# A change to a kernel

A Trainium2 kernel in raw Bass. Each change is traced through the code before it is run; then its result is given, and at the end why.

## The inputs

From the reference program:

~~~python
kernel_name = 'mk_conv_attn_hybrid_d2_conv_nhwc128_8b78d5'
~~~

The reference program's inputs, by name, type and shape:

~~~text
x: float32 [4, 32, 128, 128]
L0_conv_key_w: float32 [1, 16, 16, 9, 2]
L0_conv_key_skip_w: float32 [1, 16]
L0_conv_key_skip_b: float32 [16]
L0_conv_query_w: float32 [1, 16, 16, 9, 2]
L0_conv_query_skip_w: float32 [1, 16]
L0_conv_query_skip_b: float32 [16]
L0_conv_value_w: float32 [1, 16, 16, 9, 2]
L0_conv_value_skip_w: float32 [1, 16]
L0_conv_value_skip_b: float32 [16]
L0_conv_proj_w: float32 [16, 1, 32, 17, 2]
L0_conv_proj_skip_w: float32 [16, 1]
L0_conv_proj_skip_b: float32 [1]
L0_conv_norm1_g: float32 [1]
L0_conv_norm1_b: float32 [1]
L0_conv_attn_norm_g: float32 [1]
L0_conv_attn_norm_b: float32 [1]
L0_conv_norm2_g: float32 [1]
L0_conv_norm2_b: float32 [1]
L0_conv_mixer_w1: float32 [1, 1, 32, 17, 2]
L0_conv_mixer_skip_w1: float32 [1, 1]
L0_conv_mixer_skip_b1: float32 [1]
L0_conv_mixer_norm_g1: float32 [1]
L0_conv_mixer_norm_b1: float32 [1]
L0_conv_mixer_w2: float32 [1, 1, 32, 17, 2]
L0_conv_mixer_skip_w2: float32 [1, 1]
L0_conv_mixer_skip_b2: float32 [1]
L0_conv_mixer_norm_g2: float32 [1]
L0_conv_mixer_norm_b2: float32 [1]
L0_conv_mixer_out_g: float32 [1]
L0_conv_mixer_out_b: float32 [1]
L1_attn_rotation_params: float32 [16384]
L1_attn_entangle_params: float32 [16384]
L1_attn_Wq: float32 [128, 128]
L1_attn_Wk: float32 [128, 128]
L1_attn_Wv: float32 [128, 128]
L1_ffn_router_w: float32 [128, 8]
L1_ffn_router_b: float32 [8]
L1_ffn_expert_w: float32 [8, 128, 128]
L1_ffn_expert_b: float32 [8, 128]
~~~

## The kernel

This version passes the check below. Parts that the changes do not touch are left out, as marked.

~~~python
from contextlib import ExitStack
import numpy as np
import concourse.bass as bass
from concourse import mybir
F32 = mybir.dt.float32
F32R = mybir.dt.float32r
F16 = mybir.dt.float16
ALU = mybir.AluOpType
ACT = mybir.ActivationFunctionType
AX = mybir.AxisListType
P = 128
NB, NT, NH, NW = 4, 32, 128, 128
NI = NB * NT
# ... lines 14 to 17 left out
FM = 2 * K17
ROWS = 2 * K17
NM = ROWS * K17
MT = [(m, min(P, NM - m)) for m in range(0, NM, P)]
LOWT = 4
HC = 34
GRP = 4
# ... lines 25 to 35 left out
EXPERTS = 8
# ... lines 37 to 41 left out
def tables():
# ... lines 43 to 52 left out
    low = np.zeros((ROWS, K17))
# ... lines 54 to 56 left out
    low[0, 0] = 1
    lowm = np.zeros(P * len(MT))
# ... lines 59 to 75 left out
    parts = [('ident', np.eye(P)), ('tie', on_all(tie)), ('house', house), ('pick', pick), ('dft', dft), ('rows', idft), ('cols', idft * twice),
             ('batch', batch), ('low', lowm.reshape(len(MT), P).T), ('var', on_all(var)),
# ... lines 78 to 88 left out
class Chain:
# ... lines 90 to 95 left out
    def enter(self, it, per):
        self.before, self.per = self.n, per
        self.off = it * per
# ... lines 99 to 102 left out
def reached(eng, sem, value):
    if not (isinstance(value, int) and value <= 0):
        eng.wait_ge(sem, value)
# ... lines 106 to 108 left out
def semaphores(nc, held, stage, names):
    made = {n: nc.alloc_semaphore(f"{stage}_{n}") for n in names.split()}
    held.extend(made.values())
    return Names(made)
def memory(nc, ctx, where):
# ... lines 114 to 130 left out
    m.ps = [m.pair[i // 2][:, i % 2 * 512:i % 2 * 512 + 512] for i in range(8)]
    shared = sb(ctx, "row_stats_and_image_stage", [P, 2 * GRP * NW])
    m.st = shared[:, 0:6 * NI].rearrange("p (t s) -> p t s", s=6)
    with ExitStack() as l0:
# ... lines 135 to 142 left out
        m.rows, m.cols, m.batch, m.low, m.var = tab('rows', FM), tab('cols', FM), tab('batch'), tab('low'), tab('var')
# ... lines 144 to 161 left out
        m.turned = r[:, :]
# ... lines 163 to 169 left out
        m.rowsL = sb(l0, "rows_low", [P, 3, P], F16)[0:3 * FM]
        m.colsH = sb(l0, "cols_high", [P, P], F16)[0:FM]
        m.colsL = sb(l0, "cols_low", [P, P], F16)[0:FM]
        m.unity = sb(l0, "unity", [P, P])[:, :]
        m.ust = shared[:, :].rearrange("p (s t w) -> p s t w", s=2, t=GRP)
        m.tmp = m.modes[:, :, 0:GRP * NW]
    b = m.b[:, :, :].rearrange("p a b -> p (a b)")
    m.half33 = b[:, 0:P * FQ].rearrange("p (t x) -> p t x", t=P)
    m.three = b[:, 0:3 * P].rearrange("p (j h) -> p j h", j=3)[0:3 * FM]
    m.square = m.a[:, :, :].rearrange("p a b -> p (a b)")[:, 0:FM * FM]
    m.spreadc, m.shift, m.row8 = m.turned[:, 1408:1536], m.turned[:, 1536:1664], m.turned[0:1, 1664:1792]
    m.load = b[:, 12804:12804 + 2048].rearrange("p (s t w) -> p s t w", s=4, t=GRP)
    m.prod = b[:, 0:8192].rearrange("p (k h t) -> p k h t", k=4, h=HEADS)
    m.hg = b[:, 8448:8448 + FQ * FQ]
    m.probT = b[:, 8448:10496].rearrange("p (h t) -> p h t", h=HEADS)
    m.probD = b[:, 0:2048].rearrange("p (h t) -> p h t", h=HEADS)
    m.mixD = b[:, 2048:2176]
    m.mixT = b[:, 2176:2304]
    m.mixA = b[:, 2304:2432]
    m.score, m.expo, m.prob = (b[:, 10496 + 512 * i:11008 + 512 * i].rearrange("p (h s) -> p h s", h=HEADS)
                               for i in range(3))
    m.dcq = b[0:1, 12804:13316].rearrange("p (h s) -> p h s", h=HEADS)
    m.dck = b[0:1, 13316:15364].rearrange("p (h t) -> p h t", h=HEADS)
    m.wk = b[:, 15364:16384]
    m.zprod = b[:, 0:4096].rearrange("p (s k h t) -> p s k h t", s=2, k=4, h=4)
    m.zsum = b[:, 4096:8192].rearrange("p (c h t) -> p c h t", c=2, h=HEADS)
    with ExitStack() as l1:
        m.fk = sb(l1, "token_factors", [P, 4, NI])
        m.vH = sb(l1, "tokens_high", [P, 2, KT, D], F16)
        m.vL = sb(l1, "tokens_low", [P, 2, KT, D], F16)
        m.kH = sb(l1, "keys_high", [P, 2, SEQ], F16)
        m.kL = sb(l1, "keys_low", [P, 2, SEQ], F16)
        m.qH = sb(l1, "queries_high", [P, 2, QW], F16)
        m.qL = sb(l1, "queries_low", [P, 2, QW], F16)
        m.inner = sb(l1, "inner", [P, 2, QW])
        m.wt = sb(l1, "weights", [P, 2, QW])
        m.wH = sb(l1, "weights_high", [P, DEEP, QW], F16)
# ... lines 207 to 227 left out
        m.both = sb(l1, "both_maps", [P, 3 * D])
# ... lines 229 to 234 left out
    with ExitStack() as l2:
# ... lines 236 to 243 left out
        m.pb = sb(l2, "scaled", [P, 3, 4, D])
# ... lines 245 to 258 left out
def stage_tokens(nc, held, m, ins, tok, const):
    s = semaphores(nc, held, "tokens", "tables x weights cleared scalars v sums averaged added rooted stored ready split")
# ... lines 261 to 263 left out
    with nc.Block() as block:
        @block.sync
        def _(sp):
            for q in range(4):
                sp.dma_start(m.a[:, q * Q:q * Q + Q, :], x[:, q * Q:q * Q + Q, :]).then_inc(s.x, 16)
            sp.wait_ge(s.ready, 1)
            for q in range(4):
                sp.dma_start(tok[:, q * Q:q * Q + Q, :], m.a[:, q * Q:q * Q + Q, :]).then_inc(s.stored, 16)
            sp.wait_ge(s.stored, 64)
        @block.gpsimd
        def _(pool):
            pool.memset(m.wraw, 0.0).then_inc(s.cleared, 1)
            pool.memset(m.turned, 0.0)
# ... lines 277 to 285 left out
        def _(act):
# ... lines 287 to 290 left out
            with nc.allow_non_contiguous_dma(reason="skip weights and biases, a few numbers"):
                for i, n in enumerate(SCALARS):
# ... lines 293 to 296 left out
                for i, n in enumerate(['query', 'key', 'value', 'proj']):
# ... lines 298 to 310 left out
            act.wait_ge(s.added, 1)
            act.activation(m.spare[:, 320:352], m.spare[:, 320:352], ACT.Sqrt).then_inc(s.rooted, 1)
            act.wait_ge(s.added, 2)
# ... lines 314 to 325 left out
        def _(vec):
# ... lines 327 to 332 left out
            with vec.Fori(0, 4) as it:
                c.enter(it, 1)
                for u in range(8):
                    g = it * 8 + u
                    e = vec.bn_stats(gs[:, g, :], m.a[:, :, bass.ds(g * 4, 4)])
# ... lines 338 to 350 left out
            vec.tensor_scalar(rstd, m.ps[1][:, 0:32], EPS, None, ALU.add).then_inc(s.added, 1)
            vec.wait_ge(s.rooted, 1)
            c.step(vec.reciprocal(rstd, rstd))
            with vec.Fori(0, 4) as it:
                c.enter(it, 1)
                for u in range(8):
                    g = it * 8 + u
                    e = vec.tensor_scalar(m.a[:, :, bass.ds(g * 4, 4)], m.a[:, :, bass.ds(g * 4, 4)],
                                          mean[:, bass.ds(g, 1)], rstd[:, bass.ds(g, 1)], ALU.subtract, ALU.mult)
# ... lines 360 to 362 left out
            with vec.Fori(0, 4) as it:
                c.enter(it, 1)
                for u in range(8):
                    g = it * 8 + u
                    e = vec.bn_stats(gs[:, g, :], m.a[:, bass.ds(g * 4, 4), :].rearrange("p a b -> p (a b)"))
# ... lines 368 to 370 left out
            vec.tensor_scalar(m.col[:, 3:4], m.col[:, 3:4], EPS, None, ALU.add).then_inc(s.added, 1)
# ... lines 372 to 381 left out
def stage_forward(nc, held, m, tok):
    s = semaphores(nc, held, "forward", "in0 in1 in2 in3 first copied second evicted")
# ... lines 384 to 387 left out
    with nc.Block() as block:
        @block.sync
        def _(sp):
            def body(it):
                for u in range(UN):
                    g = it * UN + u
                    reached(sp, s.first, g - UN + 1)
                    sp.dma_start(m.load[:, u], tok_img[:, bass.ds(g * GRP, GRP), :]).then_inc(arrived[u], 16)
            body(0)
            with sp.Fori(1, NG // UN) as it:
                body(it)
        @block.tensor
        def _(pe):
            def body(it):
                for u in range(UN):
                    g = it * UN + u
                    pe.wait_ge(arrived[u], (it + 1) * 16)
                    reached(pe, s.copied, g - 1)
                    for j in range(GRP):
                        mm = pe.matmul(m.ps[u % 2][:, j * FQ:j * FQ + FQ], m.load[:, u, j, :], m.dft,
                                       start=True, stop=True)
                    mm.then_inc(s.first, 1)
            body(0)
            with pe.Fori(1, NG // UN) as it:
                body(it)
            pe.wait_ge(s.copied, NG)
            for r in range(rounds):
                reached(pe, s.evicted, r - 3)
# ... lines 416 to 420 left out
        def _(act):
            with act.Fori(0, NG // UN) as it:
                for u in range(UN):
                    g = it * UN + u
                    act.wait_ge(s.first, g + 1)
                    act.copy(m.half33[:, bass.ds(g * GRP, GRP), :],
                             m.ps[u % 2][:, 0:GRP * FQ].rearrange("p (t x) -> p t x", t=GRP)).then_inc(s.copied, 1)
# ... lines 428 to 441 left out
    c.step(vec.scalar_tensor_tensor(out=im[:, 0:K17], in0=sc, scalar=-1.0, in1=cs, op0=ALU.mult, op1=ALU.subtract))
def stage_modes(nc, held, m):
    s = semaphores(nc, held, "modes", "v modes weights high turned copied gram")
# ... lines 445 to 447 left out
    for k, (m0, n) in enumerate(MT):
        jobs += [(m.weff[:, cpt, m0:m0 + n], n, m.wT[0:n, k, cpt, :], 64, 'weights') for cpt in (0, 1)]
    for k, (m0, n) in enumerate(MT):
# ... lines 451 to 454 left out
    with nc.Block() as block:
        @block.vector
        def _(vec):
# ... lines 458 to 463 left out
            even, odd = m.spare[0:48, 0:8], m.spare[0:48, 8:16]
            vec.tensor_tensor(even, pr, nr, ALU.add)
            c.step(vec.tensor_tensor(odd, pi, ni, ALU.subtract))
            vec.tensor_scalar(pr, even, 0.5, None, ALU.mult)
            vec.tensor_scalar(nr, even, 0.5, None, ALU.mult)
            vec.tensor_scalar(pi, odd, 0.5, None, ALU.mult)
            vec.tensor_scalar(ni, odd, -0.5, None, ALU.mult)
# ... lines 471 to 510 left out
        def _(pe):
            for i, bank in enumerate(banks):
# ... lines 513 to 516 left out
                reached(pe, s.copied, i - NBK + 1)
                for j, (src, n, _, wide, _) in enumerate(bank):
                    mm = pe.transpose(m.ps[i % NBK][0:n, j * P:j * P + wide], src, m.ident[0:wide, 0:wide])
                mm.then_inc(s.turned, 1)
            pe.wait_ge(s.high, 1)
            for r, cs in enumerate(hbanks):
                i = len(banks) + r
                reached(pe, s.copied, i - NBK + 1)
                for j, k in enumerate(cs):
                    mm = pe.transpose(m.ps[i % NBK][:, j * P:j * P + P], m.hg[:, k * P:k * P + P], m.ident)
                mm.then_inc(s.turned, 1)
            for k in range(HC):
                pe.wait_ge(s.copied, len(banks) + k // 4 + 1)
# ... lines 530 to 532 left out
        def _(act):
            for i, bank in enumerate(banks):
                act.wait_ge(s.turned, i + 1)
                for j, (_, n, dst, wide, _) in enumerate(bank):
                    ins = act.copy(dst, m.ps[i % NBK][0:n, j * P:j * P + wide])
                ins.then_inc(s.copied, 1)
            for r, cs in enumerate(hbanks):
                i = len(banks) + r
                act.wait_ge(s.turned, i + 1)
                act.copy(m.gramT[:, cs[0]:cs[-1] + 1, :].rearrange("p c t -> p (c t)"),
                         m.ps[i % NBK][:, 0:P * len(cs)]).then_inc(s.copied, 1)
def stage_weights(nc, held, m):
    s = semaphores(nc, held, "weights", "v")
    w = weight_views(m)
    with nc.Block() as block:
        @block.vector
        def _(vec):
            c = Chain(vec, s.v)
            sk = m.skips
            n5 = len(MT)
# ... lines 553 to 573 left out
            vec.tensor_tensor(w.ur, w.t1, w.t3, ALU.subtract)
            c.step(vec.tensor_tensor(w.t2, pi, vr, ALU.mult))
            c.step(vec.tensor_tensor(w.ui, w.t4, w.t2, ALU.add))
# ... lines 577 to 592 left out
def weight_views(m):
# ... lines 594 to 596 left out
    w.ar, w.ai, w.an, w.ur, w.ui, w.t1, w.t2, w.t3, w.t4 = big
    w.cg, w.cm = m.wk[:, 960:976], m.wk[:, 976:992]
    w.r1, w.mix = m.wk[:, 640:656], m.wk[:, 656:688]
    w.r2, w.r3, w.one = m.wk[:, 720:736], m.wk[:, 800:816], m.wk[:, 880:912]
    return w
def stage_scores(nc, held, m):
    s = semaphores(nc, held, "scores", "v a p0 p1 p2 p3 used done sub exp cleared probs turned copied mixed mixc")
# ... lines 604 to 606 left out
    with nc.Block() as block:
        def operands(k, j):
            a, part = left[j]
            return over(m.modesT[:, k, part, :], 1, HEADS), over(a[:, k, :], 2, P)
        @block.vector
        def _(vec):
            c = Chain(vec, s.v)
            for k in range(LOWT):
                for j in (0, 1):
                    if k:
                        vec.wait_ge(s.used, 4 * (k - 1) + j + 1)
# ... lines 618 to 636 left out
            c.step(vec.tensor_reduce(w.mix, m.score.rearrange("p h s -> p s h"), AX.X, ALU.add))
            for b in range(NB):
                q = slice(NT * b, NT * b + NT)
                ins = vec.tensor_copy(m.mixD[q, NT * b:NT * b + NT], w.mix[q])
            ins.then_inc(s.probs, 1)
            vec.wait_ge(s.mixed, 1)
            c.step(vec.tensor_copy(m.mixT, m.ps[5][:, 0:P]))
            vec.scalar_tensor_tensor(out=m.mixA, in0=m.ps[5][:, 0:P], scalar=m.col[:, 0:1], in1=m.ident,
# ... lines 645 to 647 left out
            vec.wait_ge(s.mixed, 2)
            c.step(vec.tensor_copy(m.shift, m.ps[6][:, 0:P]))
        @block.gpsimd
        def _(pool):
            for k in range(LOWT):
                if k:
                    pool.wait_ge(s.used, 4 * (k - 1) + 3)
# ... lines 655 to 660 left out
        def _(act):
            for k in range(LOWT):
                if k:
                    act.wait_ge(s.used, 4 * (k - 1) + 4)
                a, part = left[3]
                for h in range(HEADS):
                    ins = act.activation(m.prod[:, 3, h, :], m.modesT[:, k, part, :], ACT.Copy, scale=a[:, k, h:h + 1])
# ... lines 668 to 670 left out
            for i in range(4):
                act.wait_ge(s.turned, i + 1)
                act.copy(m.probT[:, 4 * i:4 * i + 4, :].rearrange("p h t -> p (h t)"), m.ps[1 + i][:, :])\
                    .then_inc(s.copied, 1)
        @block.tensor
        def _(pe):
            for k in range(LOWT):
                for j in range(4):
# ... lines 679 to 682 left out
                                       start=(k == 0 and j == 0), stop=False)
                    mm.then_inc(s.used, 1)
            for b in range(NB):
                q = slice(NT * b, NT * b + NT)
                pe.matmul(m.ps[0][q, :], m.modesT[0:1, 0, 0, q], m.dcq, start=False, stop=False)
                mm = pe.matmul(m.ps[0][q, :], w.one[0:1], m.dck[:, :, q], start=False, stop=True)
            mm.then_inc(s.done, 1)
            pe.wait_ge(s.probs, 1)
            for h in range(HEADS):
                mm = pe.transpose(m.ps[1 + h // 4][:, (h % 4) * P:(h % 4) * P + P], m.probD[:, h, :], m.ident)
                if h % 4 == 3:
                    mm.then_inc(s.turned, 1)
            pe.wait_ge(s.probs, 2)
            pe.transpose(m.ps[5][:, 0:P], m.mixD, m.ident).then_inc(s.mixed, 1)
            pe.wait_ge(s.mixc, 1)
# ... lines 698 to 704 stand in the diff
    f0, f1 = (v.rearrange("p x y -> p (x y)") for v in (m.feat0, m.feat))
    steps = [(k, q) for k in range(len(MT)) for q in range(4)]
    a = m.a[:, :, :].rearrange("p a b -> p (a b)")
    with nc.Block() as block:
        @block.tensor
# ... lines 710 to 739 stand in the diff
                mm.then_inc(s.turned, 1)
        @block.scalar
        def _(act):
# ... lines 743 to 771 stand in the diff
                if q == 3:
                    vec.wait_ge(s.summed, i + 1)
                    for part in (0, 1):
                        ins = vec.tensor_reduce(m.modesT[0:n, k, part, :], m.zsum[0:n, part].rearrange("p h t -> p t h"),
                                                AX.X, ALU.add)
                    ins.then_inc(s.reduced, 1)
            vec.wait_ge(s.reduced, len(MT))
            vec.wait_ge(s.copied, len(MT))
            form_coefficients(vec, m, m.modes[:, 0], m.modes[:, 1])
        @block.gpsimd
        def _(pool):
# ... lines 783 to 788 stand in the diff
                pool.tensor_tensor(m.zsum[0:n, 1, 4 * q:4 * q + 4], m.zprod[0:n, i % 2, 2], m.zprod[0:n, i % 2, 3], ALU.add)\
                    .then_inc(s.summed, 1)
def form_coefficients(vec, m, re, im):
    g = m.coef.rearrange("p (a x) (b y) -> p a x b y", a=2, b=2)
    re, im = (v.rearrange("p (r k) -> p r k", r=ROWS) for v in (re, im))
    rp, rn, ip, im_ = re[:, 0:K17], re[:, K17:ROWS], im[:, 0:K17], im[:, K17:ROWS]
    vec.tensor_tensor(g[:, 0, :, 0], rp, rn, ALU.add)
    vec.tensor_tensor(g[:, 1, :, 1], rn, rp, ALU.subtract)
    vec.tensor_tensor(g[:, 1, :, 0], im_, ip, ALU.subtract)
    return vec.scalar_tensor_tensor(out=g[:, 0, :, 1], in0=ip, scalar=-1.0, in1=im_, op0=ALU.mult, op1=ALU.subtract)
COEF_BANKS = [list(range(i, min(FM, i + 4))) for i in range(0, FM, 4)]
def sweep(eng, step, lag):
    for u in range(UN):
        step(u, u)
    with eng.Fori(1, NG // UN) as it:
        for u in range(UN):
            step(it * UN + u, u)
# ... lines 806 to 809 left out
def group(images, g):
    return images[:, bass.ds(g * GRP, GRP), :]
# ... lines 812 to 816 left out
def stage_inverse(nc, held, m, kind, mix=None, ins=None):
    s = semaphores(nc, held, "inverse_" + kind, "in0 in1 in2 in3 v sized rooted total scaled turned high low first bhigh "
                   "blow rows used lin ready saved forward copied weights cleared algebra affine added gstat partly")
# ... lines 820 to 830 left out
    def first_mixer(pool):
# ... lines 832 to 863 left out
        pool.wait_ge(s.turned, len(COEF_BANKS))
# ... lines 865 to 873 left out
    with nc.Block() as block:
        @block.sync
        def _(sp):
            if kind == 'proj':
                mix_img = mix.rearrange("t h w -> h t w")
                for q in range(QUADS):
                    if q >= 4:
                        sp.wait_ge(s.used, 3 * (q - 3))
                    t = slice(12 * q, min(NI, 12 * q + 12))
                    sp.dma_start(m.b[:, t, :], mix_img[:, t, :]).then_inc(arrived[q % 4], 16)
                    if q == 3:
                        sp.wait_ge(s.cleared, 1)
                        load_mixer(sp, m, ins, 1, s.weights)
            if kind == 'mix1':
                x_img = ins['x'].rearrange("b t h w -> h (b t) w")
                for q in range(QUADS):
                    t = slice(12 * q, min(NI, 12 * q + 12))
                    if q >= 4:
                        sp.wait_ge(arrived[q % 4], 16 * (q // 4))
                    sp.dma_start(m.a[:, t, :], x_img[:, t, :]).then_inc(arrived[q % 4], 16)
                load_mixer(sp, m, ins, 2, s.weights)
                sp.wait_ge(s.weights, 32)
        @block.gpsimd
        def _(pool):
            if kind == 'proj':
                first_mixer(pool)
            if kind == 'mix1':
                for b in range(len(sets)):
# ... lines 902 to 904 left out
                    pool.tensor_tensor(images(m.b, b), images(m.b, b), images(m.a, b), ALU.add).then_inc(s.added, 1)
                    pool.wait_ge(s.added, b + 1)
# ... lines 907 to 913 left out
        def _(pe):
            def first(q):
# ... lines 916 to 920 left out
                for i, g in enumerate(range(4 * q, min(4 * q + 4, TRIPLES))):
                    n = min(3, NI - 3 * g)
                    part = m.ps[q % 2][0:n * FM, i * NW:i * NW + NW]
                    ch, cl = (c[:, 3 * g:3 * g + n, :].rearrange("p t x -> p (t x)") for c in (m.coefH, m.coefL))
                    pe.matmul(part, ch, m.colsH, start=True, stop=False)
                    pe.matmul(part, ch, m.colsL, start=False, stop=False)
                    mm = pe.matmul(part, cl, m.colsH, start=False, stop=True)
                mm.then_inc(s.first, 1)
            def second(b):
# ... lines 930 to 932 left out
                if b >= 4:
                    pe.wait_ge(s.used, b - 3)
                out = m.ps[2 + b % 4][:, 0:len(gs) * NW]
                part = slice(0, len(gs) * NW)
                pe.matmul(out, m.rowsH[:, j, :], m.halfH[:, q % 2, part], start=True, stop=False)
                pe.matmul(out, m.rowsL[:, j, :], m.halfH[:, q % 2, part], start=False, stop=False)
                pe.matmul(out, m.rowsH[:, j, :], m.halfL[:, q % 2, part], start=False, stop=True).then_inc(s.rows, 1)
            def forward(b):
                pe.wait_ge(s.ready, b + 1)
                if b >= 2:
                    pe.wait_ge(s.copied, b - 1)
# ... lines 944 to 950 left out
            for r, xs in enumerate(COEF_BANKS):
# ... lines 952 to 954 left out
                for i, xf in enumerate(xs):
                    mm = pe.transpose(m.ps[2 + r % 6][0:FM, i * P:i * P + P], m.coef[:, xf, :], m.ident)
                mm.then_inc(s.turned, 1)
# ... lines 958 to 970 left out
        def _(act):
            def half(q):
# ... lines 973 to 976 left out
                e = act.copy(m.halfH[:, q % 2, 0:whole], m.ps[q % 2][0:3 * FM, 0:whole])
                if q == QUADS - 1:
                    e = act.copy(m.halfH[0:2 * FM, q % 2, whole:whole + NW], m.ps[q % 2][0:2 * FM, whole:whole + NW])
                e.then_inc(s.bhigh, 1)
            def copied(b):
                act.wait_ge(s.forward, b + 1)
                n = width(b)
                act.copy(images(m.half17, b), m.ps[6 + b % 2][:, 0:n * FM].rearrange("p (t x) -> p t x", t=n))\
                    .then_inc(s.copied, 1)
            def affine(b):
                q, j, gs = sets[b]
                store, k = (m.b, 0) if kind == 'mix1' else (m.a, 6)
                for i in range(len(gs)):
                    img = 12 * q + j + 3 * i
                    e = act.activation(store[:, img, :], store[:, img, :], ACT.Identity, scale=m.aff[:, k, img:img + 1],
                                       bias=m.aff[:, k + 1, img:img + 1])
                e.then_inc(s.affine if kind == 'mix1' else s.lin, 1)
            if kind == 'proj':
                act.wait_ge(s.scaled, 1)
                act.activation(down, m.col[:, 27:28], ACT.Sqrt).then_inc(s.rooted, 1)
                act.wait_ge(s.scaled, 2)
            for r, xs in enumerate(COEF_BANKS):
                act.wait_ge(s.turned, r + 1)
# ... lines 1000 to 1002 left out
                act.activation(dst, src, ACT.Copy, scale=up[0:FM] if kind == 'proj' else 1.0).then_inc(s.high, 1)
# ... lines 1004 to 1008 left out
            for b in range(len(sets)):
                if kind == 'mix2' and b + 2 < len(sets):
                    affine(b + 2)
                if kind == 'mix1':
                    act.wait_ge(s.used, b + 1)
# ... lines 1014 to 1019 left out
                    if b >= 2:
                        copied(b - 2)
# ... lines 1022 to 1024 left out
            if kind == 'mix1':
                copied(len(sets) - 2)
                copied(len(sets) - 1)
        @block.vector
        def _(vec):
# ... lines 1030 to 1049 left out
            def statistics(b):
                vec.wait_ge(s.used, b + 1)
# ... lines 1052 to 1062 left out
            def combine(b):
# ... lines 1064 to 1077 left out
                vec.scalar_tensor_tensor(out=x, in0=y, scalar=gain, in1=x, op0=ALU.mult, op1=ALU.add).then_inc(s.used, 1)
            if kind == 'proj':
# ... lines 1080 to 1082 left out
                vec.tensor_scalar(m.col[:, 27:28], m.ps[0][:, 0:1], 2.0 ** -18, 1e-30, ALU.mult, ALU.add).then_inc(s.scaled, 1)
                vec.wait_ge(s.rooted, 1)
                vec.reciprocal(up, down).then_inc(s.scaled, 1)
                vec.wait_ge(s.scaled, 2)
            for r, xs in enumerate(COEF_BANKS):
# ... lines 1088 to 1107 left out
def stage_factors(nc, held, m):
    s = semaphores(nc, held, "factors", "v ones sums summed added rooted row column scale")
# ... lines 1110 to 1120 left out
    with nc.Block() as block:
        @block.tensor
        def _(pe):
            pe.wait_ge(s.ones, 1)
            for i, src in enumerate([total, t]):
                pe.wait_ge(s.sums, i + 1)
                pe.matmul(m.ps[i][:, 0:P], ones, src, start=True, stop=True).then_inc(s.summed, 1)
# ... lines 1128 to 1130 left out
        def _(act):
            act.wait_ge(s.added, 1)
            act.activation(root, root, ACT.Sqrt).then_inc(s.rooted, 1)
            act.wait_ge(s.added, 2)
            act.activation(root2, t, ACT.Sqrt).then_inc(s.rooted, 1)
            act.wait_ge(s.scale, 1)
            act.activation(root0, size, ACT.Sqrt).then_inc(s.rooted, 1)
        @block.vector
        def _(vec):
# ... lines 1140 to 1146 left out
            vec.wait_ge(s.summed, 1)
# ... lines 1148 to 1156 left out
            vec.wait_ge(s.summed, 2)
            c.step(vec.tensor_scalar(var, m.ps[1][:, 0:P], 1.0 / PIX, None, ALU.mult))
            vec.tensor_scalar(root, var, EPS, None, ALU.add).then_inc(s.added, 1)
# ... lines 1160 to 1164 left out
            vec.tensor_scalar(t, t, EPS, None, ALU.add).then_inc(s.added, 1)
# ... lines 1166 to 1179 left out
            vec.tensor_scalar(size, size, EPS, None, ALU.add).then_inc(s.scale, 1)
# ... lines 1181 to 1189 left out
def stage_mixer(nc, held, m):
    s = semaphores(nc, held, "mixer", "v ones second sums summed added rooted spread rows")
# ... lines 1192 to 1202 left out
    with nc.Block() as block:
        @block.tensor
        def _(pe):
            for r, (lo, hi) in enumerate(rounds):
# ... lines 1207 to 1210 left out
                if r == 0:
                    pe.wait_ge(s.sums, 1)
                    pe.matmul(m.ps[3][:, 0:P], ones, total, start=True, stop=True)
                    pe.matmul(m.ps[4][:, 0:1], total, ones[:, 0:1], start=True, stop=True).then_inc(s.summed, 1)
                if r == 1:
                    pe.wait_ge(s.sums, 2)
                    pe.matmul(m.ps[4][:, 1:2], t, ones[:, 0:1], start=True, stop=True).then_inc(s.summed, 1)
# ... lines 1218 to 1220 left out
        def _(act):
            act.wait_ge(s.added, 1)
            act.activation(root2, root2, ACT.Sqrt).then_inc(s.rooted, 1)
            act.wait_ge(s.added, 2)
            act.activation(root, root, ACT.Sqrt).then_inc(s.rooted, 1)
        @block.vector
        def _(vec):
            c = Chain(vec, s.v)
            vec.tensor_tensor(total, m.stat[:, :, 1], m.stat[:, :, 4], ALU.add).then_inc(s.sums, 1)
            vec.wait_ge(s.summed, 1)
# ... lines 1231 to 1237 left out
            for r, (lo, hi) in enumerate(rounds):
# ... lines 1239 to 1251 left out
            vec.wait_ge(s.summed, 2)
# ... lines 1253 to 1259 left out
            vec.tensor_scalar(root2, var2, EPS, None, ALU.add).then_inc(s.added, 1)
# ... lines 1261 to 1274 left out
            vec.tensor_scalar(root, vm, 0.0, EPS, ALU.max, ALU.add).then_inc(s.added, 1)
# ... lines 1276 to 1299 left out
    c.step(vec.scalar_tensor_tensor(out=dev, in0=q, scalar=1.0 / D, in1=dev, op0=ALU.mult, op1=ALU.add))
# ... lines 1301 to 1303 left out
def stage_maps(nc, held, m, ins):
    s = semaphores(nc, held, "maps", "v loaded turned turned_copied maps maps_copied housed housed_copied gram squares "
                   "totals sized rooted scaled split factor rooted_rows cast")
    names = ['L1_attn_rotation_params', 'L1_attn_entangle_params', 'L1_attn_Wq', 'L1_attn_Wk', 'L1_attn_Wv']
    raw, rawT, both, housed, housedT = m.raw, m.rawT, m.both, m.housed, m.housedT
    size, root, fs = m.size, m.root, m.fs
    with nc.Block() as block:
        @block.sync
        def _(sp):
            for i, n in enumerate(names):
# ... lines 1314 to 1316 left out
                sp.dma_start(raw[:, i, :], src).then_inc(s.loaded, 16)
        @block.tensor
        def _(pe):
# ... lines 1320 to 1322 left out
            mm.then_inc(s.turned, 1)
# ... lines 1324 to 1337 left out
        def _(act):
            act.wait_ge(s.factor, 1)
            act.activation(m.fk[:, 1], m.fk[:, 1], ACT.Sqrt).then_inc(s.rooted_rows, 1)
            act.wait_ge(s.turned, 1)
            act.copy(rawT[:, 4, :], m.ps[1][:, 0:D]).then_inc(s.turned_copied, 1)
            act.wait_ge(s.housed, 2)
            act.copy(housedT[:, :], m.ps[4][:, 0:2 * D]).then_inc(s.housed_copied, 1)
# ... lines 1345 to 1347 left out
        def _(vec):
# ... lines 1349 to 1358 left out
            vec.wait_ge(s.turned, 1)
# ... lines 1360 to 1368 left out
            for i in range(3):
                part = housed[:, i * D:i * D + D]
                c.step(vec.tensor_tensor_reduce(m.dump[:, :], part, part, 1.0, 0.0, ALU.mult, ALU.add, size[:, i:i + 1]))
# ... lines 1372 to 1396 left out
QW = 1024
QN = SEQ // QW
# ... lines 1399 to 1416 left out
def side_uses():
# ... lines 1418 to 1428 left out
    return {key: (i % 2, i // 2) for i, key in enumerate(order)}
def stage_attention(nc, held, m):
    s = semaphores(nc, held, "attn", "scored inner outer high low valued left_a left_b split prepared pool_v turned "
                   "prepared_v vec_v squared reduced key_bias norms query_high query_low row0 row1 inverse done full0 full1 "
                   "free0 free1")
    full, free, row = [s.full0, s.full1], [s.free0, s.free1], [s.row0, s.row1]
    use = side_uses()
    def side(key):
        i, n = use[key]
        return m.ps[6 + i], full[i], free[i], n
    def begin(pe, key):
        bank, _, freed, n = side(key)
# ... lines 1441 to 1444 left out
        bank, filled, _, n = side(key)
# ... lines 1446 to 1449 left out
    with nc.Block() as block:
        @block.tensor
        def _(pe):
            def scores(t):
# ... lines 1454 to 1459 left out
                if c % QN == 0 and k % PERQ == 0:
                    pe.wait_ge(s.turned, 4 * (c + k // PERQ + 1))
                par, q = c // QN % 2, c % 2
                part = slice(k * P, k * P + P)
                for i, (key, query) in enumerate(((m.kH, m.qH), (m.kH, m.qL), (m.kL, m.qH))):
                    for h in (0, 1):
                        mm = pe.matmul(m.ps[2 * (t % 2) + h], key[:, par, part], query[:, q, 512 * h:512 * h + 512],
                                       start=(i == 0), stop=(i == 2))
                mm.then_inc(s.scored, 1)
            def values(t):
# ... lines 1470 to 1475 left out
                for i, (value, weight) in enumerate(((m.vH, m.wH), (m.vL, m.wH), (m.vH, m.wL))):
# ... lines 1477 to 1491 left out
            def norm(n, i):
                if i == 0:
                    pe.wait_ge(s.turned, 4 * n + 4)
                bank = begin(pe, ('norm', n, i))
                par = n // QN % 2
                for h in (0, 1):
                    at = n % QN * QW + (2 * i + h) * P
                    for j, (key, mp) in enumerate(((m.kH, m.mapH), (m.kH, m.mapL), (m.kL, m.mapH))):
# ... lines 1500 to 1502 left out
            def norms(n):
                pe.wait_ge(s.reduced, 4 * (n + 1))
                bank = begin(pe, ('norms', n))
                pe.transpose(bank[0:PERQ, 0:P], m.sumqk[:, n % 4, 0, :], m.ident).then_inc(full[use['norms', n][0]], 1)
            def query(c, h):
                pe.wait_ge(s.turned, 4 * c + 4)
                bank = begin(pe, ('query', c, h))
                part = slice(c % QN * QW + 512 * h, c % QN * QW + 512 * h + 512)
                par = c // QN % 2
                for j, (key, g) in enumerate(((m.kH, m.gH), (m.kL, m.gH), (m.kH, m.gL))):
                    mm = pe.matmul(bank, g[:, :], key[:, par, part], start=(j == 0), stop=(j == 2))
                mm.then_inc(full[use['query', c, h][0]], 1)
            def result(c, j):
                pe.wait_ge(s.split, 2 * c + 1 + (j > 0))
                bank = begin(pe, ('result', c, j))
                for i, n in enumerate(tiles(j)):
                    part = slice(n * P, n * P + P)
                    for x, (o, w) in enumerate(((m.oH, m.wvH), (m.oH, m.wvL), (m.oL, m.wvH))):
                        mm = pe.matmul(bank[:, i * 130:i * 130 + 130], o[:, part], w[:, :], start=(x == 0), stop=(x == 2))
# ... lines 1522 to 1559 left out
        def _(act):
            def square(n, i):
                bank = arrive(act, ('norm', n, i))
                if 4 * n + i >= 2:
                    act.wait_ge(s.reduced, 4 * n + i - 1)
                act.activation(m.squares[:, i % 2, :], bank, ACT.Square).then_inc(s.squared, 1)
                act.wait_ge(s.squared, 4 * n + i + 1)
                act.sem_inc(free[use['norm', n, i][0]], 1)
            def leave(c):
# ... lines 1569 to 1571 left out
                act.activation(m.oS[:, 0:512], m.ps[4], ACT.Copy, scale=0.25).then_inc(s.left_a, 1)
# ... lines 1573 to 1575 left out
            for t in range(STEPS):
# ... lines 1577 to 1580 left out
                act.activation(m.inner[:, t % 2, :], m.pair[t % 2], ACT.Exp, scale=m.fs[:, 1:2],
# ... lines 1582 to 1594 left out
        def _(vec):
            def turned(n, low, i):
# ... lines 1597 to 1600 left out
                vec.tensor_copy((m.kL if low else m.kH)[:, n // QN % 2, at:at + 512], bank[:, 512 * i:512 * i + 512])\
                    .then_inc(s.turned, 1)
                if i == 1:
                    vec.wait_ge(s.turned, 4 * n + 2 * low + 2)
                    vec.sem_inc(free[use['turn', n, low][0]], 1)
            def reduce(n, i):
                vec.wait_ge(s.squared, 4 * n + i + 1)
                vec.tensor_reduce(m.sumqk[:, n % 4, :, 2 * i:2 * i + 2].rearrange("p x t -> p t x"),
                                  m.squares[:, i % 2, :].rearrange("p (t x d) -> p t x d", t=2, x=2), AX.X, ALU.add)\
                    .then_inc(s.reduced, 1)
            def norms(n):
# ... lines 1612 to 1621 left out
                vec.sem_inc(free[use['norms', n][0]], 1)
# ... lines 1623 to 1626 left out
            def query_low(c, h):
                bank = side(('query', c, h))[0]
                q, part = c % 2, slice(512 * h, 512 * h + 512)
                vec.wait_ge(s.query_high, 2 * c + h + 1)
                vec.scalar_tensor_tensor(out=m.qL[0:D - 1, q, part], in0=bank[0:D - 1, :], scalar=2.0 ** -6,
                                         in1=m.qH[0:D - 1, q, part], op0=ALU.mult, op1=ALU.subtract)\
                    .then_inc(s.query_low, 1)
                vec.wait_ge(s.query_low, 2 * c + h + 1)
                vec.sem_inc(free[use['query', c, h][0]], 1)
# ... lines 1636 to 1646 left out
            def result(c, n):
# ... lines 1648 to 1653 left out
                if n == tiles(j)[-1]:
                    vec.wait_ge(s.done, img + 1)
                    vec.sem_inc(free[use['result', c, j][0]], 1)
# ... lines 1657 to 1728 left out
        def _(pool):
# ... lines 1730 to 1752 left out
            def split(c, i):
                h, part = i // 2, slice(i // 2 * 512, i // 2 * 512 + 512)
# ... lines 1755 to 1760 left out
                else:
                    pool.tensor_tensor(m.oL[:, part], m.oS[:, part], m.oH[:, part], ALU.subtract).then_inc(s.split, 1)
# ... lines 1763 to 1780 left out
        def _(sp):
            for c in range(CHUNKS):
                sp.wait_ge(s.norms, 2 * c + 2)
                if c >= 2:
                    sp.wait_ge(s.scored, KT * (c - 1))
# ... lines 1786 to 1788 left out
BATCHES = [3, 5, 8, 8, 8]
# ... lines 1790 to 1804 left out
def stage_ffn(nc, held, m, ins, out):
    s = semaphores(nc, held, "ffn", "loaded cleared biased v factor rooted weights ones normed turned high low logits shifted exp copied gates squared summed floored sized "
                   "tile_d tile_a chain scaled halved paired result stored0 stored1")
    out_img = out.rearrange("b t h w -> h (b t) w")
    stored = [s.stored0, s.stored1]
# ... lines 1810 to 1820 left out
    with nc.Block() as block:
        @block.sync
        def _(sp):
            with nc.allow_non_contiguous_dma(reason="weights of the experts, once"):
                sp.dma_start(m.w8[:, 0:EXPERTS * D].rearrange("p (e c) -> p e c", e=EXPERTS),
                             ins['L1_ffn_expert_w'].rearrange("e d c -> d e c")).then_inc(s.loaded, 16)
                sp.dma_start(m.w8[:, EXPERTS * D:], ins['L1_ffn_router_w']).then_inc(s.loaded, 16)
                sp.wait_ge(s.cleared, 1)
                sp.dma_start(m.bias[D - 1:D, 0:EXPERTS * D].rearrange("p (e c) -> p e c", e=EXPERTS),
                             ins['L1_ffn_expert_b'].unsqueeze(0)).then_inc(s.biased, 16)
                sp.dma_start(m.bias[D - 1:D, EXPERTS * D:], ins['L1_ffn_router_b'].unsqueeze(0)).then_inc(s.biased, 16)
            for g in range(NG):
                sp.wait_ge(s.result, (g + 1) * GRP)
                sp.dma_start(out_img[:, g * GRP:g * GRP + GRP, :], m.y[:, g % 2]).then_inc(stored[g % 2], 16)
            for u in (0, 1):
                sp.wait_ge(stored[u], NG // 2 * 16)
        @block.tensor
        def _(pe):
            def turn(t):
# ... lines 1840 to 1843 left out
                mm.then_inc(s.turned, 1)
            def logit(t):
# ... lines 1846 to 1850 left out
                for j in range(GRP):
                    at = ((t - first[k]) * GRP + j) * 2 * EXPERTS
                    part, cols = m.ps[6][:, at:at + 2 * EXPERTS], slice(EXPERTS * D, EXPERTS * D + 2 * EXPERTS)
# ... lines 1854 to 1857 left out
            def expert(n):
# ... lines 1859 to 1862 left out
                for h, bank in ((0, m.ps[DBANK[n % 3]]), (1, m.ps[ABANK[n % 2]])):
                    if h == 0 and n >= 3:
                        pe.wait_ge(s.chain, place[n - 3, 3] + 1)
                    if h == 1 and n >= 2:
                        pe.wait_ge(s.scaled, n - 1)
# ... lines 1868 to 1879 left out
            pe.matmul(m.ps[7][:, 0:1], m.full, m.wsize[:, 0:1], start=True, stop=True).then_inc(s.summed, 1)
# ... lines 1881 to 1892 left out
        def _(act):
            def normed(t, tiles):
# ... lines 1895 to 1897 left out
                for j in tiles:
                    img = t * GRP + j
                    e = act.activation(m.ln[:, t % 4, j, 0:D - 1], m.b[:, img, 0:D - 1], ACT.Identity,
                                       scale=m.fac[:, 1, img:img + 1], bias=m.fac[:, 2, img:img + 1])
                if tiles[-1] == GRP - 1:
                    e.then_inc(s.normed, 1)
            def high(t):
                act.wait_ge(s.turned, t + 1)
                if t >= RING:
                    act.wait_ge(s.tile_a, (t - RING + 1) * GRP)
                act.copy(m.lnH[:, t % RING], banked(m, t % 2)).then_inc(s.high, 1)
            def exps_of(k):
                act.wait_ge(s.shifted, k + 1)
                part = m.ex[:, 0:BATCHES[k] * GRP, :]
                act.activation(part, part, ACT.Exp).then_inc(s.exp, 1)
            def scaled(n):
# ... lines 1914 to 1917 left out
                for e in range(4):
                    o = act.activation(m.pb[:, n % 3, e, :], m.ps[ABANK[n % 2]][:, e * D:e * D + D], ACT.Copy,
                                       scale=m.gate[:, n, 4 + e:5 + e])
                o.then_inc(s.scaled, 1)
# ... lines 1922 to 1944 left out
        def _(vec):
# ... lines 1946 to 1949 left out
            def algebra(k):
# ... lines 1951 to 1956 left out
                vec.scalar_tensor_tensor(out=logit, in0=wide[:, :, 1], scalar=down, in1=logit, op0=ALU.mult, op1=ALU.add)\
                    .then_inc(s.copied, 1)
                vec.wait_ge(s.copied, k + 1)
# ... lines 1960 to 2005 left out
            vec.wait_ge(s.summed, 1)
# ... lines 2007 to 2040 left out
        def _(pool):
# ... lines 2042 to 2044 left out
            for n in range(NI + 2):
                if n < NI:
                    pool.wait_ge(s.scaled, n + 1)
# ... lines 2048 to 2056 left out
                if 0 <= n - 2 < NI:
# ... lines 2058 to 2061 left out
                    if j == 0 and g >= 2:
                        pool.wait_ge(stored[g % 2], g // 2 * 16)
                    pool.tensor_tensor(m.y[:, g % 2, j, :], m.one[:, v % 2], m.u[:, v % 4, :], ALU.add).then_inc(s.result, 1)
def build(nc, ins, const, where, out, upto=99):
    with ExitStack() as ctx:
        tok = nc.dram_tensor("tokens_scratch", (NI, NH, NW), F32, kind="Internal").ap()
        mix = nc.dram_tensor("mixed_scratch", (NI, NH, NW), F32, kind="Internal").ap()
        m = memory(nc, ctx, where)
        held = []
# ... lines 2071 to 2102 left out
    arrays, ins = {}, {}
# ... lines 2104 to 2106 left out
        ins[name] = nc.dram_tensor(f"in_{name}", a.shape, mybir.dt.from_np(a.dtype), kind="ExternalInput").ap()
# ... lines 2108 to 2114 left out
~~~

## The check

Each version is built for the chip and then run in the instruction-level simulator with its race detector on. The run must end, and the outputs must be finite and agree with the reference within bounds. A version can fail by a data race, a semaphore race, a deadlock, NaN or inf, wrong values, a read of memory that it has not written, or a refusal by the build. The simulator fills memory that was never written with NaN and refuses most reads of bytes that still belong to an earlier tile.

## Change 1, to the kernel above

~~~diff
--- before.py
+++ after.py
@@ -698,7 +698,7 @@
             pe.matmul(m.ps[6][:, 0:P], m.spreadc, m.mixT, start=True, stop=False)
             pe.matmul(m.ps[6][:, 0:P], m.unity[0:1, :], m.row8, start=False, stop=True).then_inc(s.mixed, 1)
 def stage_mix(nc, held, m, mix):
-    s = semaphores(nc, held, "mix", "v mixed added stored xm used summed free reduced turned copied low kept")
+    s = semaphores(nc, held, "mix", "v mixed added stored xm used scaled summed free reduced turned copied low kept")
     w = weight_views(m)
     NCH = PIX // 512
     LOWS = [(0, 512), (512, 1024), (1024, FM * FM)]
@@ -710,30 +710,28 @@
         def _(pe):
             for i, (lo, hi) in enumerate(LOWS):
                 pe.matmul(m.ps[4 + i][:, 0:hi - lo], m.mixA, f0[:, lo:hi], start=True, stop=True).then_inc(s.low, 1)
-            def body(it):
-                for u in range(4):
-                    i = it * 4 + u
-                    reached(pe, s.added, i - 3)
-                    pe.matmul(m.ps[u][:, :], m.mixA, a[:, bass.ds(i * 512, 512)], start=True, stop=True)\
-                        .then_inc(s.mixed, 1)
-            body(0)
-            with pe.Fori(1, NCH // 4) as it:
-                body(it)
+            def spatial(n):
+                reached(pe, s.added, n - 1)
+                if n == 0:
+                    pe.wait_ge(s.kept, len(LOWS))
+                pe.matmul(m.ps[6 + n % 2], m.mixA, a[:, n * 512:n * 512 + 512], start=True, stop=True).then_inc(s.mixed, 1)
             for i, (k, q) in enumerate(steps):
                 m0, n = MT[k]
-                if i < 2:
-                    pe.wait_ge(s.added, NCH)
                 if i == 2:
                     pe.wait_ge(s.kept, len(LOWS))
                 reached(pe, s.used, i - 2)
+                reached(pe, s.scaled, i - 2)
                 for part in (0, 1):
                     mm = pe.matmul(m.ps[2 * (i % 3) + part][0:n, :], m.modes[:, part, m0:m0 + n],
                                    m.probT[:, 4 * q:4 * q + 4, :], start=True, stop=True)
                 mm.then_inc(s.xm, 1)
+                for j in range(2 * i, min(2 * i + 2, NCH)):
+                    spatial(j)
             for k, (m0, n) in enumerate(MT):
                 pe.wait_ge(s.reduced, k + 1)
                 if k == 0:
                     pe.wait_ge(s.used, len(steps))
+                    pe.wait_ge(s.scaled, len(steps))
                 reached(pe, s.copied, k - 2)
                 for part in (0, 1):
                     mm = pe.transpose(m.ps[k % 3][:, part * P:part * P + n], m.modesT[0:n, k, part, :], m.ident[0:n, 0:n])
@@ -743,29 +741,35 @@
             for i, (lo, hi) in enumerate(LOWS):
                 act.wait_ge(s.low, i + 1)
                 act.copy(f1[:, lo:hi], m.ps[4 + i][:, 0:hi - lo]).then_inc(s.kept, 1)
+            for i, (k, q) in enumerate(steps):
+                n = MT[k][1]
+                act.wait_ge(s.xm, i + 1)
+                reached(act, s.summed, i - 1)
+                for h in range(4):
+                    o = act.activation(m.zprod[0:n, i % 2, 3, h, :], m.ps[2 * (i % 3) + 1][0:n, h * P:h * P + P], ACT.Copy,
+                                       scale=w.ur[0:n, k, 4 * q + h:4 * q + h + 1])
+                o.then_inc(s.scaled, 1)
+                for j in range(2 * i, min(2 * i + 2, NCH)):
+                    act.wait_ge(s.mixed, j + 1)
+                    act.copy(a[:, j * 512:j * 512 + 512], m.ps[6 + j % 2]).then_inc(s.added, 1)
             for k, (m0, n) in enumerate(MT):
                 act.wait_ge(s.turned, k + 1)
                 src = m.ps[k % 3][:, 0:2 * P].rearrange("p (c n) -> p c n", c=2)[:, :, 0:n]
                 act.copy(m.modes[:, :, m0:m0 + n], src).then_inc(s.copied, 1)
         @block.sync
         def _(sp):
-            sp.wait_ge(s.added, NCH)
             for q in range(4):
+                sp.wait_ge(s.added, NCH // 4 * (q + 1))
                 sp.dma_start(mix[:, 32 * q:32 * q + 32, :], m.a[:, 32 * q:32 * q + 32, :]).then_inc(s.stored, 16)
             sp.wait_ge(s.stored, 64)
         @block.vector
         def _(vec):
             c = Chain(vec, s.v)
-            with vec.Fori(0, NCH // 4) as it:
-                for u in range(4):
-                    i = it * 4 + u
-                    vec.wait_ge(s.mixed, i + 1)
-                    vec.tensor_copy(a[:, bass.ds(i * 512, 512)], m.ps[u][:, :]).then_inc(s.added, 1)
             for i, (k, q) in enumerate(steps):
                 n = MT[k][1]
                 vec.wait_ge(s.xm, i + 1)
                 reached(vec, s.summed, i - 1)
-                for j, (part, u) in enumerate([(0, w.ur), (1, w.ui), (0, w.ui), (1, w.ur)]):
+                for j, (part, u) in enumerate([(0, w.ur), (1, w.ui), (0, w.ui)]):
                     src = m.ps[2 * (i % 3) + part][0:n, :].rearrange("p (h t) -> p h t", h=4)
                     ins = vec.tensor_tensor(m.zprod[0:n, i % 2, j], src, over(u[0:n, k, 4 * q:4 * q + 4], 2, P), ALU.mult)
                 ins.then_inc(s.used, 1)
@@ -783,6 +787,7 @@
             for i, (k, q) in enumerate(steps):
                 n = MT[k][1]
                 pool.wait_ge(s.used, i + 1)
+                pool.wait_ge(s.scaled, i + 1)
                 if q == 0:
                     reached(pool, s.reduced, k)
                 pool.tensor_tensor(m.zsum[0:n, 0, 4 * q:4 * q + 4], m.zprod[0:n, i % 2, 0], m.zprod[0:n, i % 2, 1], ALU.subtract)
~~~

### Trace

1. The hunks in order.
 - `stage_mix` semaphore list: `scaled` is added.
 - PE: the `Fori` body (banks 0 to 3, `s.added` lag) becomes `spatial(n)` on banks 6 and 7. The guard `if i < 2: pe.wait_ge(s.added, NCH)` is removed and `reached(pe, s.scaled, i - 2)` added. Two spatial chunks follow each step, and the transposes also wait `s.scaled`.
 - ACT: a new loop writes `zprod[..., 3]` from bank `2 * (i % 3) + 1` with scale `w.ur`, then copies banks 6/7 into `a`.
 - SP: each quarter waits `NCH // 4 * (q + 1)`.
 - DVE: the copy loop is removed and `j = 3` leaves the product list.
 - Pool: a wait on `s.scaled` is added.

2. Constants. `PIX` is 128·128 = 16384, so `NCH` = 32. `HC = 34` and the 1156-column low map fit `FM` = 34 and `K17` = 17. `NM` is 578 and `MT` has 5 entries, the last of 66 rows. `steps` has 20 entries. Chunks are `range(2*i, min(2*i+2, 32))`: i = 0 gives 0 and 1, i = 8 gives 16 and 17, i = 15 gives 30 and 31, i = 16 to 19 give none. All 32 chunks are covered once.

3. Banks 6 and 7. Is low product 2, in bank 6, overwritten before ACT reads it? `if n == 0: pe.wait_ge(s.kept, len(LOWS))` requires all three copies to be complete. Then `spatial(2)` needs `added >= 1` (chunk 0 copied from bank 6), `spatial(3)` needs 2, and `spatial(31)` needs 30. Each wait matches the copy of chunk n-2, so the reuse is ordered.

4. Banks 0 to 5. Step 2 writes banks 4 and 5, and its `kept` wait covers lows 0 and 1. Step 3 reuses 0 and 1 after `used >= 1` and `scaled >= 1`. Step 19 waits 17 on each, so both readers of step 16 have finished. The transposes into banks 0 to 2 wait 20 on both. Write against read is closed on every trip.

5. Can two readers meet in one bank? At step 0, DVE waits `xm >= 1` and its second product (part 1, `w.ui`) reads `m.ps[1]`. ACT waits the same `xm >= 1` and reads `m.ps[2 * (i % 3) + 1]`, also bank 1, in four activations. `used` and `scaled` are waited on by PE and Pool, never by ACT or DVE against each other. The Trainium skill's PSUM page states that reads against reads of one bank and quadrant by ScalarE and VectorE at the same time raise `PSUM_COLLISION`. DVE spends its first product on bank 0 while ACT starts in bank 1. Whether they overlap depends on timing, but nothing forbids it, at any step.

6. The removed wait. `if i < 2: pe.wait_ge(s.added, NCH)` kept step 0, and so every `zprod` write, behind all 32 spatial products. Which bytes do those products still need? `spatial` reads `m.mixA`, defined as `b[:, 2304:2432]`. `m.zprod = b[:, 0:4096].rearrange("p (s k h t) ...", s=2, k=4, h=4)` has slots of 2048 elements. Slot 1, product 0 runs from 2048 to 2560, and head 2 of it is 2304 to 2432, exactly `mixA`.

7. Is something else holding the step 1 write back? DVE at i = 1 waits `xm >= 2` and `reached(vec, s.summed, 0)`, which emits no wait. It then writes `m.zprod[0:128, 1, 0]`. PE increments `xm` to 2 with the step 1 matmuls and afterwards issues `spatial(2)` and `spatial(3)`, which read `mixA`. Their waits are `added >= 1` and `added >= 2`, both set by ACT copies of chunks 0 and 1. ACT makes those copies after its own step 0, without waiting for DVE's step 1. PE waits `used >= 1` only at step 3. So DVE's write and these two reads are unordered in both directions.

8. Later trips. At step 4 PE waits `used >= 2`, so DVE's step 1 products are already in `mixA`. `spatial(8)` onward multiplies `a` by products rather than by the mixing matrix. Those chunks would be wrong even on a friendly schedule, and SP stores them into `mix`. The unordered pair of step 7 comes earlier than this.

9. Product slots between ACT and Pool. ACT's step 2 writes slot 0 product 3 after `summed >= 1`, and step 19 after 18. Pool waits `scaled >= i + 1` before adding product 3. DVE's write of products 0 to 2 follows the same lag. Product 3 of slot 1 is 3584 to 4096 and stays clear of `mixA`.

10. In-place `a`. ACT copies chunk j after `mixed >= j + 1`, so the matmul reading that chunk has completed. SP's quarter q covers 32·128 = 4096 columns, or 8 chunks, and waits 8, 16, 24, 32. `added` comes from ACT alone, so the thresholds name the right copies.

11. Cycles. ACT at step i needs `summed` i-1, hence Pool step i-2. Pool at q = 0 needs `reduced >= k`, which DVE issues after `summed` 4k. PE at `spatial(2i+1)` needs `added` 2i, from ACT step i-1. Each wait points to earlier work, and `scaled` reaches 20. No loop forms.

12. Operands. The ACT scale `w.ur[0:n, k, 4*q+h:4*q+h+1]` is one value per partition. Output is fp32 SBUF and input is PSUM, both allowed for ScalarE. The body of `big` is left out, but `ur` is indexed in the same three dimensions by the DVE product. The 66-row tail starts at partition 0 on both sides.

13. Weighing. The overwrite of `mixA` by `zprod` slot 1 at step 1 is unordered with `spatial(2)` and `spatial(3)` whatever the timing. The shared read of bank `2 * (i % 3) + 1` by ACT and DVE is a second unordered pair, already possible at step 0. Both are conflicts of access that the race detector should report before final values are compared. Wrong values would follow from step 8 otherwise. The forecast is a failure by data race.

Verdict before the run: it fails with a data race (chance of passing: 2 in 100).

### Result

The version failed with a data race.

~~~text
PsumBankConflict: PSUM bank conflict (core 0): Activation READ(banks_0) and the earlier DVE READ(banks_0) both use PSUM bank 1, partitions 0-31, and nothing orders them: the earlier instruction is DVE instruction #225 and engine Activation is only synchronized with DVE instructions through #223.
Prior Instruction I-1923 : DVE TensorTensor out=[dt.float32@images_b_set+512:[[16384, 128], [1, 512]]] in=[dt.float32@banks_0_set+512:[[1024, 128], [1, 512]], dt.float32@images_b_set+15924:[[16384, 128], [1, 4], [0, 128]]] op=AluOpType.mult 
Current Instruction I-1717 : ACT Activation wait:S[mix_xm]>=1 out=[dt.float32@images_b_set+1536:[[16384, 128], [1, 128]]] in=[dt.float32@banks_0_set+512:[[1024, 128], [1, 128]], 0, dt.float32@images_b_set+15844:[[16384, 128], [1, 1]], 0] func=ActivationFunctionType.Copy 
~~~

## Trying a fix

Step 5 found it: DVE #225 is step 0's product 1 and the ACT activation product 3, both reading bank 1. ACT must wait for `used`. Steps 6 to 8 found the second fault: `mixA` needs columns outside `zprod`, such as the gap between `zsum` and `probT`.

~~~diff
--- before.py
+++ after.py
@@ -186,5 +186,5 @@
     m.mixD = b[:, 2048:2176]
     m.mixT = b[:, 2176:2304]
-    m.mixA = b[:, 2304:2432]
+    m.mixA = b[:, 8192:8320]
     m.score, m.expo, m.prob = (b[:, 10496 + 512 * i:11008 + 512 * i].rearrange("p (h s) -> p h s", h=HEADS)
                                for i in range(3))
@@ -745,4 +745,5 @@
                 n = MT[k][1]
                 act.wait_ge(s.xm, i + 1)
+                act.wait_ge(s.used, i + 1)
                 reached(act, s.summed, i - 1)
                 for h in range(4):
~~~

The `used` wait puts ACT's read of bank 1 after all DVE reads of that step; DVE raises it before any wait on that step's sum, so no loop forms. Columns 8192 to 8320 lie past `zsum`, `zprod` and `prod` and before `probT`. A left-out view or a left-out use of the old columns is the remaining risk; it seems small. Chance of passing: 88 in 100.

The patched version passed the check.

The pass confirms the two hunks together; neither was tested alone, and the patched version was not run on a chip. They cure both faults, with more order than needed: ACT now also waits for DVE's third product, which reads the other bank. That keeps ACT's product of a step from overlapping any of DVE's products of the same step. A count raised by product 1 would do. A left-out use of `b`'s columns was guessed absent.

## Why change 1 failed

The deciding rule is in the Trainium skill's PSUM page: ScalarE and VectorE must not read one bank and quadrant at once, or `PSUM_COLLISION` is raised and the readers mostly get wrong data. Before the change DVE formed all four products in its own queue, so only one engine read the matmul results of a step. A chip would be harmed when the reads overlap; that was not run.

The trace in hindsight. Step 5 decided it and holds. The message confirms the missing order; it does not say whether the reads overlapped in time.

Step 2 rests on the left-out values of `PIX` and `K17`, inferred as 16384 and 17.

Steps 6 to 8 name a second fault, which the message does not report. Step 7 holds for `spatial(2)` and `spatial(3)`; the unordered reads run on to `spatial(7)`: PE first waits `used` >= 2 at step 4, ahead of `spatial(8)`, and ACT's copies that those reads wait for do not depend on DVE's step 1. The patched version does not have this fault, because `m.mixA` moves to `b[:, 8192:8320]`. Its effect alone was not run.

To carry over. When part of a step's work on PSUM moves to another engine, list which bank and quadrant each engine accesses after the shared wait, and require an order by semaphores, direct or through other engines, between two engines' accesses to one bank and quadrant, reads against reads included. When a change drops a wait that held a phase back, check which operands of the earlier phase lie under the later phase's output buffer.
